# A change to a kernel

A Trainium2 kernel in Tile. Each change is traced through the code before it is run; then its result is given, and at the end why.

## The inputs

From the reference program:

~~~python
kernel_name = 'mk_adj_preln_d1_adj_512_d36d89'
def setup_inputs(seed: int = 0):
    np.random.seed(seed)
    _w = jnp.asarray
    def _rec_inputs():
        import jax
        import jax.numpy as jnp
        _gk = jax.random.key(seed)
        x = -0.0002928 + 1 * jax.random.normal(jax.random.fold_in(_gk, 1), (16, 1024, 512), jnp.float32)
        _w = (1.0 + jnp.arange(1024, dtype=jnp.float32)) ** -0.5
        _w = _w / _w.mean()
        _pij = jnp.clip(0.00390625 * _w[:, None] * _w[None, :], 0.0, 1.0)
        _a = jax.random.uniform(jax.random.fold_in(_gk, 2), (1024, 1024)) < _pij
        _a = jnp.logical_or(_a, jnp.eye(1024, dtype=bool))
        _af = _a.astype(jnp.float32)
        adj = _af
        return x, adj
    x, adj = _rec_inputs()
    def _L0_gnn_setup():
        import jax, jax.numpy as jnp
        import numpy as np
        B, N, D = (4, 2048, 512)
        H, HD = (8, 64)
        key = jax.random.key(seed)
        ks = jax.random.split(key, 6)
        x = jax.random.normal(ks[0], (B, N, D), dtype=jnp.float32)
        adj = (jax.random.uniform(ks[1], (N, N)) < 0.1).astype(jnp.float32)
        adj = jnp.maximum(adj, jnp.eye(N, dtype=jnp.float32))
        s = 0.02
        Wq = jax.random.normal(ks[2], (D, H * HD), dtype=jnp.float32) * s
        Wk = jax.random.normal(ks[3], (D, H * HD), dtype=jnp.float32) * s
        Wv = jax.random.normal(ks[4], (D, H * HD), dtype=jnp.float32) * s
        bq = jnp.zeros((H * HD,), dtype=jnp.float32)
        bk = jnp.zeros((H * HD,), dtype=jnp.float32)
        bv = jnp.zeros((H * HD,), dtype=jnp.float32)
        return {'x': x, 'adj': adj, 'Wq': Wq, 'bq': bq, 'Wk': Wk, 'bk': bk, 'Wv': Wv, 'bv': bv}
    _L0_gnn_all = _L0_gnn_setup()
    _L0_gnn_in = {k: v for k, v in _L0_gnn_all.items() if k in ('Wq', 'bq', 'Wk', 'bk', 'Wv', 'bv', )}
    del _L0_gnn_all
    return {
        "x": x,
        "adj": adj,
        "L0_gnn_Wq": _L0_gnn_in["Wq"],
        "L0_gnn_bq": _L0_gnn_in["bq"],
        "L0_gnn_Wk": _L0_gnn_in["Wk"],
        "L0_gnn_bk": _L0_gnn_in["bk"],
        "L0_gnn_Wv": _L0_gnn_in["Wv"],
        "L0_gnn_bv": _L0_gnn_in["bv"],
    }
~~~

## The kernel

This version passes the check below. Lines that stand in the diff are not repeated here, as marked.

~~~python
from contextlib import ExitStack
import concourse.bass as bass
import concourse.tile as tile
from concourse import mybir
from concourse.bass import ts
# ... lines 6 to 12 stand in the diff
AX = mybir.AxisListType
P = 128
H = 8
HD = 64
EPS = 1e-5
# ... lines 18 to 250 stand in the diff
    NT, NH, DC = N // P, N // 512, D // P
    TH = NT // NH
    with ExitStack() as ctx:
        pool = lambda name, bufs=1, **k: ctx.enter_context(tc.tile_pool(name=name, bufs=bufs, **k))
        const = pool("g_const")
        one = pool("g_one")
        work = pool("g_work", 2)
        ps = pool("g_ps", 2, space=bass.MemoryType.PSUM)
        ident = const.tile([P, P], F32, tag="ident", name="g_ident")
        make_identity(nc, ident)
        minus_half = const.tile([P, 1], F32, tag="mhalf", name="g_minus_half")
        nc.gpsimd.memset(minus_half, -0.5)
        W, bias = {}, {}
        for name, w, vec in (("k", Wk, bk), ("q", Wq, bq), ("v", Wv, bv)):
            W[name] = const.tile([P, DC, H * HD], F32, tag="w" + name, name="g_w" + name)
            nc.sync.dma_start(W[name], w.rearrange("(c p) n -> p c n", p=P))
            if name == "v":
                bias[name] = const.tile([P, H * HD], F32, tag="bv", name="g_bv_rows")
                src = bass.AP(tensor=vec.tensor, offset=vec.offset, ap=[[0, P], [1, H * HD]])
            else:
                bias[name] = const.tile([P, DC], F32, tag="b" + name, name=f"g_b{name}_cols")
                src = vec.rearrange("(c p) -> p c", p=P)
            nc.sync.dma_start(bias[name], src)
        mask = const.tile([P, NT, N], F32, tag="mask", name="g_mask")
        for t in range(NT):
            nc.sync.dma_start(mask[:, t, :], adj[ts(t, P), :])
            nc.vector.tensor_scalar(mask[:, t, :], mask[:, t, :], 0.0, BIG, op0=ALU.is_equal, op1=ALU.mult)
        with tc.For_i(0, B, 1) as b:
            X = one.tile([P, NT, D], F32, tag="x", name="g_x")
            nc.sync.dma_start(X, x[bass.ds(b, 1), :, :].rearrange("o (t p) d -> p (o t) d", p=P))
            HT = one.tile([P, DC, N], F32, tag="hT", name="g_hT")
            for t in range(NT):
                st = work.tile([P, nc.vector.BN_STATS_DIM], F32, tag="st", name=f"g_st_{t}")
                mv = work.tile([P, nc.vector.BN_AGGR_DIM], F32, tag="mv", name=f"g_mv_{t}")
                rstd = work.tile([P, 1], F32, tag="rstd", name=f"g_rstd_{t}")
                nc.vector.bn_stats(st, X[:, t, :])
                nc.vector.bn_aggr(mv, st)
                nc.vector.tensor_scalar_add(rstd, mv[:, 1:2], EPS)
                nc.gpsimd.tensor_tensor(rstd, rstd, minus_half, ALU.pow)
                hn = work.tile([P, D], F32, tag="hn", name=f"g_hn_{t}")
                nc.vector.tensor_scalar(hn, X[:, t, :], mv[:, 0:1], rstd, op0=ALU.subtract, op1=ALU.mult)
                pt = ps.tile([P, DC, P], F32, tag="a", name=f"g_pht_{t}")
                for c in range(DC):
                    nc.tensor.transpose(pt[:, c, :], hn[:, ts(c, P)], ident)
                nc.scalar.activation(HT[:, :, ts(t, P)], pt, AF.Relu)
            QT = one.tile([P, DC, N], F32, tag="qT", name="g_qT")
            KT = one.tile([P, DC, N], F32, tag="kT", name="g_kT")
            V = one.tile([P, NT, H * HD], F32, tag="v", name="g_v")
            for name, dst in (("q", QT), ("k", KT)):
                for p in range(DC):
                    for hf in range(NH):
                        acc = ps.tile([P, 512], F32, tag="a", name=f"g_p{name}_{p}_{hf}")
                        for c in range(DC):
                            nc.tensor.matmul(acc, W[name][:, c, ts(p, P)], HT[:, c, ts(hf, 512)], start=(c == 0), stop=(c == DC - 1))
                        d, bcol = dst[:, p, ts(hf, 512)], bias[name][:, p : p + 1]
                        if name == "q":
                            nc.vector.tensor_scalar(d, acc, bcol, -(HD**-0.5), op0=ALU.add, op1=ALU.mult)
                        else:
                            nc.scalar.activation(d, acc, AF.Identity, bias=bcol)
            for t in range(NT):
                acc = ps.tile([P, 512], F32, tag="a", name=f"g_pv_{t}")
                for c in range(DC):
                    nc.tensor.matmul(acc, HT[:, c, ts(t, P)], W["v"][:, c, :], start=(c == 0), stop=(c == DC - 1))
                nc.vector.tensor_add(V[:, t, :], acc, bias["v"])
            for it in range(NT):
                inv = work.tile([P, H], F32, tag="sum", name=f"g_sum_{it}")
                o = work.tile([P, D], F32, tag="o", name=f"g_o_{it}")
                for h in range(H):
                    p, rows = h // 2, slice((h % 2) * HD, (h % 2) * HD + HD)
                    sc = ps.tile([P, NH, 512], F32, tag="s", name=f"g_s_{it}_{h}", bufs=1)
                    for hf in range(NH):
                        nc.tensor.matmul(sc[:, hf, :], QT[rows, p, ts(it, P)], KT[rows, p, ts(hf, 512)], start=True, stop=True)
                    s = work.tile([P, N], F32, tag="S", name=f"g_S_{it}_{h}")
                    nmax = work.tile([P, 1], F32, tag="nmax", name=f"g_nmax_{it}_{h}")
                    nc.vector.tensor_tensor_reduce(
                        s, sc.rearrange("p a b -> p (a b)"), mask[:, it, :], 1.0, 3.0e38, ALU.add, ALU.min, nmax
                    )
                    nc.scalar.activation(s, s, AF.Exp, bias=nmax, scale=-1.0, accum_out=inv[:, h : h + 1])
                    pt = work.tile([P, NT, P], F32, tag="PT", name=f"g_PT_{it}_{h}")
                    for g in range(NT // 4):
                        pp = ps.tile([P, 4, P], F32, tag="a", name=f"g_pt_{it}_{h}_{g}")
                        for j in range(4):
                            nc.tensor.transpose(pp[:, j, :], s[:, ts(4 * g + j, P)], ident)
                        nc.vector.tensor_copy(pt[:, 4 * g : 4 * g + 4, :], pp)
                    po = ps.tile([P, HD], F32, tag="o", name=f"g_po_{it}_{h}")
                    for t in range(NT):
                        nc.tensor.matmul(po, pt[:, t, :], V[:, t, ts(h, HD)], start=(t == 0), stop=(t == NT - 1))
                    nc.vector.tensor_copy(o[:, ts(h, HD)], po)
                nc.vector.reciprocal(inv, inv)
                nc.vector.tensor_mul(
                    o.rearrange("p (h d) -> p h d", h=H),
                    o.rearrange("p (h d) -> p h d", h=H),
                    inv[:, :, None].to_broadcast([P, H, HD]),
# ... lines 344 to 364 stand in the diff
    ctx: ExitStack,
    tc: tile.TileContext,
    x: bass.AP,
    adj: bass.AP,
    Wq: bass.AP,
    bq: bass.AP,
    Wk: bass.AP,
    bk: bass.AP,
    Wv: bass.AP,
    bv: bass.AP,
    out: bass.AP,
# ... lines 376 to 386 stand in the diff
_INS = ["x", "adj", "L0_gnn_Wq", "L0_gnn_bq", "L0_gnn_Wk", "L0_gnn_bk", "L0_gnn_Wv", "L0_gnn_bv"]
_OUTS = [((16, 1024, 512), "float32")]
def kernel(**inputs):
    import numpy as _np
    import concourse.bacc as _bacc
    import concourse.tile as _tile
    from concourse import mybir as _mybir
    from concourse.bass_utils import run_bass_kernel_spmd as _run
    nc = _bacc.Bacc("TRN2", target_bir_lowering=False, num_devices=1)
    arrays, args = {}, []
    for name in _INS:
        a = _np.ascontiguousarray(inputs[name])
        arrays[f"in_{name}_dram"] = a
        args.append(nc.dram_tensor(f"in_{name}_dram", a.shape, _mybir.dt.from_np(a.dtype), kind="ExternalInput").ap())
    for i, (shape, dtype) in enumerate(_OUTS):
        dt = _mybir.dt.from_np(_np.dtype(dtype))
        args.append(nc.dram_tensor(f"out_{i}_dram", shape, dt, kind="ExternalOutput").ap())
    with _tile.TileContext(nc) as tc:
        gnn_attention_kernel(tc, *args)
    r = _run(nc, [arrays], core_ids=[0])
    got = tuple(r.results[0][f"out_{i}_dram"] for i in range(len(_OUTS)))
    return got[0]
~~~

## The check

Each version is built for the chip and then run in the instruction-level simulator with its race detector on. The run must end, and the outputs must be finite and agree with the reference within bounds. A version can fail by a data race, a semaphore race, a deadlock, NaN or inf, wrong values, a read of memory that it has not written, or a refusal by the build. The simulator fills memory that was never written with NaN and refuses most reads of bytes that still belong to an earlier tile. Tile gives a tile its slot at its first write; tiles of one tag take their slots in the order in which the code first writes them, while other ready work may be reordered; a deadlock over slots is found when the kernel is built.

## Change 1, to the kernel above

~~~diff
--- before.py
+++ after.py
@@ -6,7 +6,6 @@
 from concourse.masks import make_identity
 from concourse._compat import with_exitstack
 F32 = mybir.dt.float32
-BF16 = mybir.dt.bfloat16
 I32 = mybir.dt.int32
 AF = mybir.ActivationFunctionType
 ALU = mybir.AluOpType
@@ -18,233 +17,362 @@
 BIG = 1e9
 SUM_MAX = 2.0**40
 SUM_MIN = 2.0**-30
-def main_path(tc, x, adj, Wq, bq, Wk, bk, Wv, bv, out, sums):
+CAPS = (11, 8, 6, 5, 4, 4, 3, 2)
+PIECE = 5
+PIECES = 17
+LIST = CAPS[0] + PIECE * PIECES
+UNITS = ((0, 0, 6), (-1, 0, 5), (0, 6, 5), (1, 0, 4), (1, 4, 4), (2, 0, 6), (3, 0, 5), (4, 0, 4), (5, 0, 4), (6, 0, 3), (7, 0, 2))
+UMAX = max(n for _, _, n in UNITS)
+SLOTS = sum(n for _, _, n in UNITS)
+def main_path(tc, x, adj, Wq, bq, Wk, bk, Wv, bv, out, sums, cover):
     nc = tc.nc
     B, N, D = x.shape
     NT = N // P
-    NH = N // 512
-    TH = NT // NH
     DC = D // P
-    ITS = DC * NH
+    NU = len(UNITS)
+    x_rows = x.rearrange("b n d -> (b n) d")
+    out_rows = out.rearrange("b n d -> (b n) d")
+    on = bass.IndirectOffsetOnAxis
     with ExitStack() as ctx:
         pool = lambda name, bufs=1, **k: ctx.enter_context(tc.tile_pool(name=name, bufs=bufs, **k))
         const = pool("const")
-        xpool = pool("xpool", 4)
-        hpool = pool("hpool", 4)
-        kqpool = pool("kqpool", 2)
-        vpool = pool("vpool", 2)
-        ppool = pool("ppool", 12)
-        apool = pool("apool", 2)
+        xpool = pool("xpool", 14)
+        hpool = pool("hpool", 2)
+        htpool = pool("htpool", 12)
+        kvpool = pool("kvpool", 3)
+        gpool = pool("gpool", 3)
         work = pool("work", 2)
         small = pool("small", 4)
+        wpool = pool("wpool", 3)
+        dram = pool("dram", 3, space=bass.MemoryType.DRAM)
         psum = bass.MemoryType.PSUM
-        ps_s = pool("ps_s", 2, space=psum)
-        ps_o = pool("ps_o", 1, space=psum)
+        ps_h = pool("ps_h", 1, space=psum)
+        ps_kv = pool("ps_kv", 2, space=psum)
+        ps_q = pool("ps_q", 2, space=psum)
         ps_a = pool("ps_a", 2, space=psum)
-        X, HT, Q, K, V = {}, {}, {}, {}, {}
-        def load_x(b, t):
-            X[b, t] = xpool.tile([P, D], F32, tag="x", name=f"x_{b}_{t}")
-            nc.sync.dma_start(X[b, t], x[b, ts(t, P), :])
-        for t in range(2):
-            load_x(0, t)
+        ps_n = pool("ps_n", 1, space=psum)
+        def adj_tile(name):
+            return gpool.tile([P, 4, N], F32, tag="g", name=name)
+        adj_a = [adj_tile(f"adj_{g}") for g in range(NT // 4)]
+        for t in range(NT):
+            nc.sync.dma_start(adj_a[t // 4][:, t % 4, :], adj[ts(t, P), :])
         ident = const.tile([P, P], F32, tag="ident", name="ident")
         make_identity(nc, ident)
-        ones = const.tile([P, HD], F32, tag="ones", name="ones")
-        nc.gpsimd.memset(ones, 1.0)
         minus_half = const.tile([P, 1], F32, tag="mhalf", name="minus_half")
         nc.gpsimd.memset(minus_half, -0.5)
+        rows = gpool.tile([P, 5, N], F32, tag="g", name="rows")
+        iota, key_row, rank_row, from_end, junk = (rows[:, k, :] for k in range(5))
+        nc.gpsimd.iota(iota, pattern=[[1, N]], base=0, channel_multiplier=0, allow_small_or_imprecise_dtypes=True)
+        place = const.tile([P, NT], F32, tag="place", name="place")
+        nc.gpsimd.iota(place, pattern=[[P, NT]], base=0, channel_multiplier=1, allow_small_or_imprecise_dtypes=True)
+        below = const.tile([P, P], F32, tag="below", name="below")
+        nc.vector.tensor_scalar(below, iota[:, :P], place[:, 0:1], None, op0=ALU.is_gt)
         W = {}
         bias = {}
-        for name, w, vec in (("k", Wk, bk), ("q", Wq, bq), ("v", Wv, bv)):
+        for name, w, vec in (("k", Wk, bk), ("v", Wv, bv), ("q", Wq, bq)):
             W[name] = const.tile([P, DC, H * HD], F32, tag="w" + name, name="w" + name)
             nc.sync.dma_start(W[name], w.rearrange("(c p) n -> p c n", p=P))
-            if name == "v":
-                bias[name] = const.tile([P, H * HD], F32, tag="bv", name="bv_rows")
-                src = bass.AP(tensor=vec.tensor, offset=vec.offset, ap=[[0, P], [1, H * HD]])
-            else:
-                bias[name] = const.tile([P, DC], F32, tag="b" + name, name=f"b{name}_cols")
-                src = vec.rearrange("(c p) -> p c", p=P)
-            nc.sync.dma_start(bias[name], src)
-        mask = const.tile([P, NT, N], BF16, tag="mask", name="mask")
-        def make_mask(qt):
-            row = ppool.tile([P, N], F32, tag="p", name=f"adj_{qt}")
-            nc.sync.dma_start(row, adj[ts(qt, P), :])
-            nc.vector.tensor_scalar(row, row, 0.0, -BIG * HD**0.5, op0=ALU.is_equal, op1=ALU.mult)
-            for g in range(NT // 4):
-                pt = ps_a.tile([P, 4, P], F32, tag="acc", name=f"pmask_{qt}_{g}")
+            bias[name] = const.tile([P, H * HD], F32, tag="b" + name, name=f"b{name}_rows")
+            nc.sync.dma_start(bias[name], bass.AP(tensor=vec.tensor, offset=vec.offset, ap=[[0, P], [1, H * HD]]))
+        degree = const.tile([P, NT], F32, tag="degree", name="degree")
+        key = const.tile([P, NT], F32, tag="key", name="key")
+        rank = const.tile([P, NT], F32, tag="rank", name="rank")
+        perm_f = const.tile([P, NT], F32, tag="perm_f", name="perm_f")
+        perm = const.tile([P, NT], I32, tag="perm", name="perm")
+        for t in range(NT):
+            nc.vector.tensor_scalar(
+                junk, adj_a[t // 4][:, t % 4, :], 0.0, None, op0=ALU.not_equal, op1=ALU.add, accum_out=degree[:, t : t + 1]
+            )
+        nc.vector.scalar_tensor_tensor(key, degree, float(N), place, op0=ALU.mult, op1=ALU.subtract)
+        def as_row(row, col, name):
+            for half in range(2):
+                pt = ps_q.tile([P, 4, P], F32, tag="q", name=f"p_{name}_{half}")
                 for j in range(4):
-                    nc.tensor.transpose(pt[:, j, :], row[:, ts(4 * g + j, P)], ident)
-                nc.scalar.copy(mask[:, 4 * g : 4 * g + 4, ts(qt, P)], pt)
-        def norm(b, t):
+                    t = 4 * half + j
+                    nc.tensor.transpose(pt[:, j, :], col[:, t : t + 1].to_broadcast([P, P]), ident)
+                nc.scalar.copy(row[:, ts(half, 512)], pt.rearrange("p j q -> p (j q)"))
+        as_row(key_row, key, "key_row")
+        for t in range(NT):
+            nc.vector.tensor_scalar(
+                junk, key_row, key[:, t : t + 1], None, op0=ALU.is_gt, op1=ALU.add, accum_out=rank[:, t : t + 1]
+            )
+        as_row(rank_row, rank, "rank_row")
+        for t in range(NT):
+            nc.vector.scalar_tensor_tensor(
+                junk, rank_row, place[:, t : t + 1], iota, op0=ALU.is_equal, op1=ALU.mult, accum_out=perm_f[:, t : t + 1]
+            )
+            nc.vector.tensor_copy(perm[:, t : t + 1], perm_f[:, t : t + 1])
+        X, HN, HT, KV, ST = {}, {}, {}, {}, {}
+        def load_x(n):
+            b, t = divmod(n, NT)
+            X[n] = xpool.tile([P, D], F32, tag="x", name=f"x_{b}_{t}")
+            nc.gpsimd.indirect_dma_start(
+                out=X[n][:], out_offset=None, in_=x_rows, in_offset=on(ap=perm[:, t : t + 1], axis=0), element_offset=b * N * D
+            )
+        def stats(n):
+            b, t = divmod(n, NT)
             st = small.tile([P, nc.vector.BN_STATS_DIM], F32, tag="st", name=f"st_{b}_{t}")
             mv = small.tile([P, nc.vector.BN_AGGR_DIM], F32, tag="mv", name=f"mv_{b}_{t}")
             rstd = small.tile([P, 1], F32, tag="rstd", name=f"rstd_{b}_{t}")
-            shift = small.tile([P, 1], F32, tag="shift", name=f"shift_{b}_{t}")
-            nc.vector.bn_stats(st, X[b, t])
+            nc.vector.bn_stats(st, X[n])
             nc.vector.bn_aggr(mv, st)
             nc.vector.tensor_scalar_add(rstd, mv[:, 1:2], EPS)
             nc.gpsimd.tensor_tensor(rstd, rstd, minus_half, ALU.pow)
+            ST[n] = mv, rstd
+        def norm(n):
+            b, t = divmod(n, NT)
+            mv, rstd = ST.pop(n)
+            shift = small.tile([P, 1], F32, tag="shift", name=f"shift_{b}_{t}")
             nc.vector.scalar_tensor_tensor(shift, mv[:, 0:1], -1.0, rstd, op0=ALU.mult, op1=ALU.mult)
-            nc.scalar.activation(X[b, t], X[b, t], AF.Relu, bias=shift, scale=rstd)
-        def flip(b, t):
-            hf, tt = divmod(t, TH)
-            if tt == 0:
-                HT[b, hf] = hpool.tile([P, DC, 512], F32, tag="hT", name=f"hT_{b}_{hf}")
-            pt = ps_a.tile([P, DC, P], F32, tag="acc", name=f"pht_{b}_{t}")
-            hn = X.pop((b, t))
+            HN[n] = hpool.tile([P, D], F32, tag="h", name=f"h_{b}_{t}")
+            nc.scalar.activation(HN[n], X[n], AF.Relu, bias=shift, scale=rstd)
+        def flip(n):
+            b, t = divmod(n, NT)
+            hn = HN.pop(n)
+            pt = ps_h.tile([P, DC, P], F32, tag="pht", name=f"pht_{b}_{t}")
             for c in range(DC):
                 nc.tensor.transpose(pt[:, c, :], hn[:, ts(c, P)], ident)
-            nc.scalar.copy(HT[b, hf][:, :, ts(tt, P)], pt)
-        def proj_k(b, p, hf):
-            if hf == 0:
-                K[b, p] = kqpool.tile([P, N], F32, tag="k", name=f"kT_{b}_{p}")
-            acc = ps_a.tile([P, 512], F32, tag="acc", name=f"pk_{b}_{p}_{hf}")
+            HT[n] = htpool.tile([P, DC, P], F32, tag="hT", name=f"hT_{b}_{t}")
+            nc.scalar.copy(HT[n], pt)
+        def project(pt, name, n):
             for c in range(DC):
-                nc.tensor.matmul(acc, W["k"][:, c, ts(p, P)], HT[b, hf][:, c, :], start=(c == 0), stop=(c == DC - 1))
-            nc.scalar.activation(K[b, p][:, ts(hf, 512)], acc, AF.Identity, bias=bias["k"][:, p : p + 1])
-        def proj_q(b, p, hf):
-            Q[b, p, hf] = kqpool.tile([P, 512], F32, tag="q", name=f"qT_{b}_{p}_{hf}", bufs=3)
-            acc = ps_a.tile([P, 512], F32, tag="acc", name=f"pq_{b}_{p}_{hf}")
-            for c in range(DC):
-                nc.tensor.matmul(acc, W["q"][:, c, ts(p, P)], HT[b, hf][:, c, :], start=(c == 0), stop=(c == DC - 1))
-            nc.vector.tensor_scalar(Q[b, p, hf], acc, bias["q"][:, p : p + 1], None, op0=ALU.add)
-        def proj_v(b, t):
+                nc.tensor.matmul(pt, HT[n][:, c, :], W[name][:, c, :], start=(c == 0), stop=(c == DC - 1))
+        def proj_kv(n):
+            b, t = divmod(n, NT)
             if t == 0:
-                V[b] = vpool.tile([P, NT, H * HD], F32, tag="v", name=f"v_{b}")
-            hf, tt = divmod(t, TH)
-            acc = ps_a.tile([P, 512], F32, tag="acc", name=f"pv_{b}_{t}")
-            for c in range(DC):
-                nc.tensor.matmul(acc, HT[b, hf][:, c, ts(tt, P)], W["v"][:, c, :], start=(c == 0), stop=(c == DC - 1))
-            nc.vector.tensor_add(V[b][:, t, :], acc, bias["v"])
-        PR, ACC, OT, RS, XR = {}, {}, {}, {}, {}
-        def where(i):
-            b, j = divmod(i, ITS)
-            return b, j // NH, j % NH
-        def scores(i, kt):
-            b, p, qh = where(i)
-            ps = ps_s.tile([P, 2, 512], F32, tag="s", name=f"ps_{i}_{kt}")
-            for r in range(2):
-                rows = slice(r * HD, r * HD + HD)
-                nc.tensor.matmul(ps[:, r, :], K[b, p][rows, ts(kt, P)], Q[b, p, qh][rows, :], start=True, stop=True)
-            pr = PR[i, kt] = ppool.tile([P, 2, 512], F32, tag="p", name=f"p_{i}_{kt}")
-            m = mask[:, kt, ts(qh, 512)]
-            nc.vector.tensor_tensor(pr, ps, m[:, None, :].to_broadcast([P, 2, 512]), ALU.add)
-            nc.scalar.activation(pr, pr, AF.Exp, scale=HD**-0.5)
-            if kt == 1:
-                ACC[i] = apool.tile([P, 2, 512], F32, tag="a", name=f"a_{i}")
-                nc.gpsimd.tensor_tensor(ACC[i], PR[i, 0], pr, ALU.add)
-            elif kt > 1:
-                nc.gpsimd.tensor_tensor(ACC[i], ACC[i], pr, ALU.add)
-        def weighted_sum(i):
-            b, p, qh = where(i)
-            po = ps_o.tile([P, 512], F32, tag="o", name=f"po_{i}")
-            for kt in range(NT):
-                pr = PR.pop((i, kt))
-                for r in range(2):
-                    rows = slice(r * HD, r * HD + HD)
-                    nc.tensor.matmul(
-                        po[rows, :],
-                        V[b][:, kt, p * P + r * HD : p * P + r * HD + HD],
-                        pr[:, r, :],
-                        start=(kt == 0),
-                        stop=(kt == NT - 1),
-                    )
-            pr_sum = ps_o.tile([P, 512], F32, tag="r", name=f"pr_{i}")
-            acc = ACC.pop(i)
-            for r in range(2):
-                rows = slice(r * HD, r * HD + HD)
-                nc.tensor.matmul(pr_sum[rows, :], ones, acc[:, r, :], start=True, stop=True)
-            OT[i] = work.tile([P, 512], F32, tag="ot", name=f"ot_{i}")
-            nc.scalar.copy(OT[i], po)
-            RS[i] = work.tile([P, 512], F32, tag="rs", name=f"rs_{i}")
-            nc.scalar.copy(RS[i], pr_sum)
-            XR[i] = work.tile([P, TH, P], F32, tag="xr", name=f"xr_{i}")
-            nc.sync.dma_start(XR[i], rows_of(x, i))
-        def rows_of(a, i):
-            b, p, qh = where(i)
-            return a[b, ts(qh, 512), ts(p, P)].rearrange("(t q) d -> q t d", q=P)
-        def finish(i):
-            pt = ps_a.tile([P, TH, P], F32, tag="acc", name=f"prt_{i}")
-            rs = RS.pop(i)
-            for t in range(TH):
-                nc.tensor.transpose(pt[:, t, :], rs[:, ts(t, P)], ident)
-            s = sums[:, i, :]
-            nc.vector.tensor_scalar(s.rearrange("q (t r) -> q t r", r=2), pt[:, :, 0:P:HD], 2.0**-60, None, op0=ALU.max)
-            inv = small.tile([P, 2 * TH], F32, tag="inv", name=f"inv_{i}")
+                KV[b] = dram.tile([N, 2 * D], F32, tag="kv", name=f"kv_{b}")
+            kv = kvpool.tile([P, 2, D], F32, tag="kvt", name=f"kvt_{b}_{t}")
+            for j, name in enumerate("kv"):
+                pt = ps_kv.tile([P, D], F32, tag="pkv", name=f"p{name}_{b}_{t}")
+                project(pt, name, n)
+                nc.vector.tensor_tensor(kv[:, j, :], pt, bias[name], ALU.add)
+            nc.sync.dma_start(KV[b][ts(t, P), :], kv.rearrange("p j d -> p (j d)"))
+        spot = const.tile([P, SLOTS], F32, tag="spot", name="spot")
+        index = const.tile([P, SLOTS], I32, tag="index", name="index")
+        mask = const.tile([P, SLOTS], F32, tag="mask", name="mask")
+        first_col = {}
+        col = 0
+        for tile_, first, count in UNITS:
+            first_col[tile_, first] = col
+            col += count
+        owner = const.tile([P, P], F32, tag="owner", name="owner")
+        owner_t = const.tile([P, P], F32, tag="owner_t", name="owner_t")
+        def spread(t, found):
+            for tile_, first, count in UNITS:
+                if tile_ == t:
+                    c = first_col[t, first]
+                    nc.vector.tensor_copy(spot[:, c : c + count], found[:, first : first + count])
+        def make_lists():
+            nc.vector.tensor_scalar(from_end, rank_row, -1.0, float(N), op0=ALU.mult, op1=ALU.add)
+            adj_p = [adj_tile(f"adj_sorted_{g}") for g in range(NT // 4)]
+            for t in range(NT):
+                row = adj_p[t // 4][:, t % 4, :]
+                nc.gpsimd.indirect_dma_start(out=row, out_offset=None, in_=adj, in_offset=on(ap=perm[:, t : t + 1], axis=0))
+                nc.vector.scalar_tensor_tensor(row, row, 0.0, from_end, op0=ALU.not_equal, op1=ALU.mult)
+                if t:
+                    found = small.tile([P, 8], F32, tag="found", name=f"found_{t}")
+                    nc.vector.max(found, row)
+                    spread(t, found)
+            row = adj_p[0][:, 0, :]
+            found = const.tile([P, LIST + 1], F32, tag="found0", name="found_0")
+            for k in range(LIST // 8):
+                nc.vector.max(found[:, ts(k, 8)], row)
+                if k < LIST // 8 - 1:
+                    nc.vector.match_replace(row, found[:, ts(k, 8)], row, 0.0)
+            spread(0, found)
+            rest = found[:, CAPS[0] : LIST]
+            flag = small.tile([P, PIECES], F32, tag="flag", name="flag")
+            count = small.tile([P, 1], F32, tag="count", name="count")
+            nc.vector.tensor_scalar(
+                flag, rest.rearrange("p (c k) -> p c k", k=PIECE)[:, :, 0], 0.0, None, op0=ALU.is_gt, op1=ALU.add, accum_out=count
+            )
+            before = ps_n.tile([P, 1], F32, tag="n", name="p_before")
+            nc.tensor.matmul(before, below, count, start=True, stop=True)
+            begin = found[:, LIST : LIST + 1]
+            nc.vector.tensor_copy(begin, before)
+            end = small.tile([P, 1], F32, tag="end", name="end")
+            nc.vector.tensor_tensor(end, begin, count, ALU.add)
+            nc.vector.tensor_scalar(owner, iota[:, :P], end, None, op0=ALU.is_lt)
+            nc.vector.scalar_tensor_tensor(owner, iota[:, :P], begin, owner, op0=ALU.is_ge, op1=ALU.mult)
+            p_ot = ps_h.tile([P, P], F32, tag="pht", name="p_owner_t")
+            nc.tensor.transpose(p_ot, owner, ident)
+            nc.scalar.copy(owner_t, p_ot)
+            width = LIST + 1 - CAPS[0]
+            p_list = ps_n.tile([P, width], F32, tag="n", name="p_list")
+            nc.tensor.matmul(p_list, owner, found[:, CAPS[0] : LIST + 1], start=True, stop=True)
+            part = small.tile([P, 1], F32, tag="part", name="part")
+            nc.vector.tensor_tensor(part, place[:, 0:1], p_list[:, width - 1 : width], ALU.subtract)
+            pick = small.tile([P, PIECES], F32, tag="pick", name="pick")
+            nc.vector.tensor_scalar(pick, iota[:, :PIECES], part, None, op0=ALU.is_equal)
+            picked = small.tile([P, PIECES, PIECE], F32, tag="picked", name="picked")
+            nc.vector.tensor_tensor(
+                picked,
+                p_list[:, : PIECES * PIECE].rearrange("p (c k) -> p c k", k=PIECE),
+                pick[:, :, None].to_broadcast([P, PIECES, PIECE]),
+                ALU.mult,
+            )
+            c = first_col[-1, 0]
+            nc.vector.tensor_reduce(spot[:, c : c + PIECE], picked.rearrange("p c k -> p k c"), AX.X, ALU.add)
+            at = small.tile([P, SLOTS], F32, tag="at", name="at")
+            nc.vector.tensor_scalar(at, spot, -1.0, float(N), op0=ALU.mult, op1=ALU.add)
+            nc.vector.tensor_scalar(index, at, float(N - 1), None, op0=ALU.min)
+            nc.vector.tensor_scalar(mask, spot, 0.0, -BIG * HD**0.5, op0=ALU.is_equal, op1=ALU.mult)
+            used = small.tile([P, SLOTS], F32, tag="used", name="used")
+            nc.vector.tensor_scalar(used, spot, 0.0, None, op0=ALU.is_gt, op1=ALU.add, accum_out=cover[:, 0:1])
+            nc.vector.tensor_reduce(cover[:, 1:2], degree, AX.X, ALU.add)
+        Q, G, WT, ACC = {}, {}, {}, {}
+        def queries(b, t):
+            pt = ps_q.tile([P, D], F32, tag="q", name=f"pq_{b}_{t}")
+            if t >= 0:
+                project(pt, "q", b * NT + t)
+                HT.pop(b * NT + t)
+            else:
+                nc.tensor.matmul(pt, owner, Q[b, 0], start=True, stop=True)
+                Q[b, t] = pt
+                return
+            if t == 0:
+                q = Q[b, t] = work.tile([P, D], F32, tag="q0", name=f"q0_{b}")
+            else:
+                q = Q[b, t] = pt
+            nc.vector.tensor_tensor(q, pt, bias["q"], ALU.add)
+        def gather(i):
+            b, u = divmod(i, NU)
+            t, first, count = UNITS[u]
+            c = first_col[t, first]
+            G[i] = gpool.tile([P, UMAX, 2, D], F32, tag="g", name=f"g_{b}_{u}")
+            for s in range(count):
+                nc.gpsimd.indirect_dma_start(
+                    out=G[i][:, s].rearrange("p j d -> p (j d)"),
+                    out_offset=None,
+                    in_=KV[b][:],
+                    in_offset=on(ap=index[:, c + s : c + s + 1], axis=0),
+                )
+        def score(i):
+            b, u = divmod(i, NU)
+            t, first, count = UNITS[u]
+            c = first_col[t, first]
+            k = G[i][:, :count, 0, :]
+            nc.vector.tensor_tensor(k, k, Q[b, t][:, None, :].to_broadcast([P, count, D]), ALU.mult)
+            if first == 0:
+                WT[b, t] = wpool.tile([P, CAPS[t] if t >= 0 else PIECE, H], F32, tag="w" if t else "w0", name=f"w_{b}_{t}")
+            w = WT[b, t][:, first : first + count, :]
+            nc.vector.tensor_reduce(w, k.rearrange("p s (h d) -> p s h d", h=H), AX.X, ALU.add)
+            nc.vector.tensor_tensor(w, w, mask[:, c : c + count, None].to_broadcast([P, count, H]), ALU.add)
+            nc.scalar.activation(w, w, AF.Exp, scale=HD**-0.5)
+        ON_ACT = ()
+        def weigh(i):
+            b, u = divmod(i, NU)
+            t, first, count = UNITS[u]
+            v = G[i][:, :count, 1, :].rearrange("p s (h d) -> p s h d", h=H)
+            w = WT[b, t][:, first : first + count, :]
+            if u in ON_ACT:
+                for s in range(count):
+                    for h in range(H):
+                        nc.scalar.mul(v[:, s, h, :], v[:, s, h, :], w[:, s, h : h + 1])
+            else:
+                nc.vector.tensor_tensor(v, v, w[:, :, :, None].to_broadcast([P, count, H, HD]), ALU.mult)
+        BY_REDUCE = (1,)
+        def add_up(i):
+            b, u = divmod(i, NU)
+            t, first, count = UNITS[u]
+            v = G.pop(i)[:, :count, 1, :]
+            home = max(t, 0)
+            units = [k for k, (t_, _, _) in enumerate(UNITS) if max(t_, 0) == home]
+            if u == units[0]:
+                ACC[b, home] = ps_a.tile([P, D], F32, tag="acc", name=f"acc_{b}_{home}")
+            acc = ACC[b, home]
+            if u in BY_REDUCE:
+                r = work.tile([P, D], F32, tag="r", name=f"r_{b}_{u}")
+                nc.vector.tensor_reduce(r, v.rearrange("p s d -> p d s"), AX.X, ALU.add)
+                terms = [r]
+            else:
+                terms = [v[:, s, :] for s in range(count)]
+            for k, term in enumerate(terms):
+                nc.tensor.matmul(
+                    acc,
+                    owner_t if t < 0 else ident,
+                    term,
+                    start=(u == units[0] and k == 0),
+                    stop=(u == units[-1] and k == len(terms) - 1),
+                )
+        def finish(b, t):
+            s = sums[:, b * NT + t, :]
+            nc.vector.tensor_reduce(s, WT.pop((b, t)).rearrange("p s h -> p h s"), AX.X, ALU.add)
+            if t == 0:
+                more = small.tile([P, H], F32, tag="more", name=f"more_{b}")
+                nc.vector.tensor_reduce(more, WT.pop((b, -1)).rearrange("p s h -> p h s"), AX.X, ALU.add)
+                pt = ps_n.tile([P, H], F32, tag="n", name=f"p_more_{b}")
+                nc.tensor.matmul(pt, owner_t, more, start=True, stop=True)
+                nc.vector.tensor_tensor(s, s, pt, ALU.add)
+            inv = small.tile([P, H], F32, tag="inv", name=f"inv_{b}_{t}")
             nc.vector.reciprocal(inv, s)
-            pt = ps_a.tile([P, TH, P], F32, tag="acc", name=f"pot_{i}")
-            ot = OT.pop(i)
-            for t in range(TH):
-                nc.tensor.transpose(pt[:, t, :], ot[:, ts(t, P)], ident)
-            o = work.tile([P, TH, P], F32, tag="o", name=f"o_{i}")
+            o = work.tile([P, D], F32, tag="o", name=f"o_{b}_{t}")
             nc.vector.tensor_mul(
-                o.rearrange("q t (r d) -> q (t r) d", r=2),
-                pt.rearrange("q t (r d) -> q (t r) d", r=2),
-                inv[:, :, None].to_broadcast([P, 2 * TH, HD]),
-            )
-            nc.gpsimd.tensor_tensor(o, o, XR.pop(i), ALU.add)
-            nc.sync.dma_start(rows_of(out, i), o)
-        def fillers(i):
-            b, p, qh = where(i)
-            j = i % ITS
-            nb, np_ = (b, p + 1) if p + 1 < DC else (b + 1, 0)
-            groups = []
-            if qh == 0:
-                groups.append((proj_q, b, p, 1))
-                if nb < B:
-                    groups += [(proj_k, nb, np_, 0), (proj_k, nb, np_, 1)]
-            else:
-                if nb < B:
-                    groups.append((proj_q, nb, np_, 0))
-                if b + 1 < B:
-                    groups += [(proj_v, b + 1, j - 1), (proj_v, b + 1, j)]
-            out = [[], [], [], []]
-            for place, g in zip((0, 2, 3), groups):
-                out[place].append(g)
-            if i:
-                out[1].append((weighted_sum, i - 1))
-                out[2].append((finish, i - 1))
-            flips = {0: (0, 1), 1: (2,), 2: (3,), 3: (4,), 4: (5,), 5: (6, 7)}
-            if b + 1 < B:
-                for n, t in enumerate(flips.get(j, ())):
-                    out[0 if n == 0 else 3].insert(0, (flip, b + 1, t))
-                for t in ((2, 3), (4,), (5,), (6,), (7,), ())[j] if j < 6 else ():
-                    out[1].append((load_norm, b + 1, t))
-            if j == 6 and b + 2 < B:
-                out[1] += [(load_norm, b + 2, 0)]
-            if j == 7 and b + 2 < B:
-                out[1] += [(load_norm, b + 2, 1)]
-            return out
-        def load_norm(b, t):
-            load_x(b, t)
-            norm(b, t)
-        for t in range(NT):
-            if t >= 2:
-                load_x(0, t)
-            norm(0, t)
-            flip(0, t)
-        for t in range(TH):
-            make_mask(t)
-        proj_k(0, 0, 0)
-        proj_k(0, 0, 1)
-        proj_q(0, 0, 0)
-        for t in range(TH, NT):
-            make_mask(t)
-        for t in range(NT):
-            proj_v(0, t)
-        if B > 1:
-            load_norm(1, 0)
-            load_norm(1, 1)
-        total = B * ITS
-        for i in range(total):
-            fill = fillers(i)
-            for quarter in range(4):
-                scores(i, 2 * quarter)
-                scores(i, 2 * quarter + 1)
-                for f, *a in fill[quarter]:
-                    f(*a)
-        weighted_sum(total - 1)
-        finish(total - 1)
+                o.rearrange("p (h d) -> p h d", h=H),
+                ACC.pop((b, t)).rearrange("p (h d) -> p h d", h=H),
+                inv[:, :, None].to_broadcast([P, H, HD]),
+            )
+            nc.gpsimd.tensor_tensor(o, o, X.pop(b * NT + t), ALU.add)
+            nc.gpsimd.indirect_dma_start(
+                out=out_rows, out_offset=on(ap=perm[:, t : t + 1], axis=0), in_=o[:], in_offset=None, element_offset=b * N * D
+            )
+        tiles = B * NT
+        done = [0]
+        def ahead(n):
+            if n + 4 < tiles:
+                load_x(n + 4)
+            if n + 2 < tiles:
+                stats(n + 2)
+            if n + 1 < tiles:
+                flip(n + 1)
+            proj_kv(n)
+            if n + 2 < tiles:
+                norm(n + 2)
+        def go_ahead(target):
+            while done[0] < min(tiles, target):
+                ahead(done[0])
+                done[0] += 1
+        for n in range(min(4, tiles)):
+            load_x(n)
+        for n in range(min(2, tiles)):
+            stats(n)
+            norm(n)
+        flip(0)
+        make_lists()
+        LEAD = 2
+        with tc.manual_schedule(engines={mybir.EngineType.PE, mybir.EngineType.DVE, mybir.EngineType.Activation, mybir.EngineType.Pool}):
+            go_ahead(NT + LEAD)
+            total = B * NU
+            gather(0)
+            gather(1)
+            queries(0, 0)
+            passed = 0
+            for i in range(total):
+                b, u = divmod(i, NU)
+                if u == 0:
+                    passed = 0
+                passed += UNITS[u][2]
+                score(i)
+                if i:
+                    weigh(i - 1)
+                go_ahead(NT * (b + 1) + LEAD + NT * passed // SLOTS)
+                if i + 1 < total:
+                    nb, nu = divmod(i + 1, NU)
+                    nt = UNITS[nu][0]
+                    if (nb, nt) not in Q:
+                        queries(nb, nt)
+                if i:
+                    add_up(i - 1)
+                if i + 2 < total:
+                    gather(i + 2)
+                if i:
+                    pb, pu = divmod(i - 1, NU)
+                    home = max(UNITS[pu][0], 0)
+                    if pu == NU - 1 or max(UNITS[pu + 1][0], 0) != home:
+                        finish(pb, home)
+            weigh(total - 1)
+            add_up(total - 1)
+            finish(B - 1, NT - 1)
 def general_path(tc, x, adj, Wq, bq, Wk, bk, Wv, bv, out):
     nc = tc.nc
     B, N, D = x.shape
@@ -344,21 +472,25 @@
                 )
                 nc.vector.tensor_add(o, o, X[:, it, :])
                 nc.sync.dma_start(out[bass.ds(b, 1), ts(it, P), :].rearrange("o p d -> p (o d)"), o)
-def all_rows_fine(tc, pool, sums, count):
+def all_rows_fine(tc, pool, sums, cover, count):
     nc = tc.nc
     flat = sums.rearrange("p i s -> p (i s)")
-    both = pool.tile([P, 2], F32, tag="c_both", name="c_both")
+    both = pool.tile([P, 4], F32, tag="c_both", name="c_both")
     nc.vector.tensor_reduce(both[:, 0:1], flat, AX.X, ALU.add)
     nc.vector.tensor_reduce(both[:, 1:2], flat, AX.X, ALU.min)
     nc.vector.tensor_scalar(both[:, 0:1], both[:, 0:1], SUM_MAX, None, op0=ALU.is_lt)
     nc.vector.tensor_scalar(both[:, 1:2], both[:, 1:2], SUM_MIN, None, op0=ALU.is_gt)
+    nc.vector.tensor_copy(both[:, 2:4], cover)
     ones = pool.tile([P, 1], F32, tag="c_ones", name="c_ones")
     nc.gpsimd.memset(ones, 1.0)
     with tc.tile_pool(name="c_ps", bufs=1, space=bass.MemoryType.PSUM) as ps:
-        n = ps.tile([1, 2], F32, tag="n", name="c_n")
+        n = ps.tile([1, 4], F32, tag="n", name="c_n")
         nc.tensor.matmul(n, ones, both, start=True, stop=True)
+        got = pool.tile([1, 4], F32, tag="c_got", name="c_got")
+        nc.vector.tensor_copy(got, n)
+        nc.vector.tensor_tensor(got[:, 2:3], got[:, 2:3], got[:, 3:4], ALU.subtract)
         total = pool.tile([1, 1], F32, tag="c_total", name="c_total")
-        nc.vector.tensor_reduce(total, n, AX.X, ALU.add)
+        nc.vector.tensor_reduce(total, got[:, 0:3], AX.X, ALU.add)
         nc.vector.tensor_scalar(count, total, 2.0 * P, None, op0=ALU.is_equal)
 @with_exitstack
 def gnn_attention_kernel(
@@ -376,11 +508,12 @@
 ):
     B, N, D = x.shape
     keep = ctx.enter_context(tc.tile_pool(name="keep", bufs=1))
-    sums = keep.tile([P, B * (D // P) * (N // 512), 2 * (512 // P)], F32, tag="sums", name="sums")
-    main_path(tc, x, adj, Wq, bq, Wk, bk, Wv, bv, out, sums)
+    sums = keep.tile([P, B * (N // P), H], F32, tag="sums", name="sums")
+    cover = keep.tile([P, 2], F32, tag="cover", name="cover")
+    main_path(tc, x, adj, Wq, bq, Wk, bk, Wv, bv, out, sums, cover)
     fine = keep.tile([1, 1], I32, tag="fine", name="fine")
     with tc.tile_pool(name="c_sb", bufs=1) as pool:
-        all_rows_fine(tc, pool, sums, fine)
+        all_rows_fine(tc, pool, sums, cover, fine)
     ok = tc.nc.values_load(fine, min_val=0, max_val=1)
     with tc.If(ok == 0):
         general_path(tc, x, adj, Wq, bq, Wk, bk, Wv, bv, out)
~~~

### Trace

**Step 1. The diff in order.**
- Header: `BF16` goes. New `CAPS`, `PIECE`, `LIST` = 11 + 85 = 96, `UNITS` (11 units), `UMAX` = 6, `SLOTS` = 48.
- Pools: `xpool` 14, `hpool` 2, `htpool` 12, `kvpool` 3, `gpool` 3, `work` 2, `small` 4, `wpool` 3, a DRAM pool of 3, and five PSUM pools of 1+2+2+2+1.
- Setup: degree, key, rank and `perm` are computed; rows of `x` are gathered by `perm`.
- `make_lists`: `spot`, `index`, `mask`, `owner`, `owner_t`, `cover`.
- K and V go to DRAM `KV[b]` and are gathered per slot. `score`, `weigh`, `add_up` and `finish` follow.
- The main loop stands inside `tc.manual_schedule` for PE, DVE, Activation and Pool.
- `all_rows_fine` checks four columns; `sums` becomes [P, 128, 8].

**Step 2. Space.** PSUM takes 1+2+2+2+1 = 8 banks, each tile at most 2 KiB, so it fits exactly. SBUF bytes per partition: const about 33984, x 28672, h 4096, hT 24576, kv 12288, g 3 × 24576 = 73728, work 12288, small about 4992, w about 1824, keep about 4160. The sum is about 200608, against about 208 KiB usable (the Trainium skill's SBUF page). It fits by roughly 12 KiB.

**Step 3. Permutation.** `key` is degree × 1024 − place, unique and below 2^24. `rank` counts larger keys. `as_row` transposes a broadcast column, so `row[:, t*128+q]` equals `col[q, t]`. `perm_f` sums iota where the rank equals the place, if `accum_out` is a sum there; the printed lines do not show that. With a sum, `perm` is the sorted order.

**Step 4. Lists.** Is every column of `found` written? Twelve maxima fill 0..95, and `begin` fills 96. Is every column of `spot` written? Columns 6..10 come from the `picked` reduction and the others from `spread`; together they make 48. Unused slots have `at` = 1024, which `ALU.min` turns into 1023, within the 1024 rows of `KV[b]`. Unused pieces have a zero `p_list`, hence spot 0 and a mask of −8e9, which exp turns into 0. `below[k,m]` = m > k gives the exclusive prefix. These close.

**Step 5. The guard.** Per partition the two flags sum to 128 each in `n`, and covered minus degree is 0 when all edges fit, giving 256 = 2P. Otherwise `general_path` overwrites the output. The logic closes.

**Step 6. `gpool` slots.** The order is adj_0, adj_1, rows, adj_sorted_0, adj_sorted_1, g_0. The first two are released after `degree`, and `rows` after `pick`, all before the manual block. In the loop, `gather(i + 2)` follows `add_up(i - 1)`, so units i, i+1 and i+2 are held: three slots. This closes.

**Step 7. `htpool`, 12 slots.** `flip(n + 1)` makes HT[n+1]; `queries` reads HT last, after `proj_kv`. After `go_ahead(NT + LEAD)` = 10 trips, HT[0..10] exist, 11 tiles. `queries(0, 0)` ends HT[0]. At i = 0 the target is 11 and HT[11] is made: 1..11 live. At i = 2 the target is 12: 1..12 live, exactly 12; then `queries(0, 1)` ends HT[1]. At i = 3 the target is 13: 2..13 live, again 12. This closes for these trips.

**Step 8. `xpool`, 14 slots.** How long does each X live? `stats` and `norm` read it, and the last reader is `nc.gpsimd.tensor_tensor(o, o, X.pop(b * NT + t), ALU.add)` in `finish`. Norm writes into a separate `HN[n]`, so X stays held until `finish`.

Loads: `for n in range(min(4, tiles)): load_x(n)` makes X[0..3]. `go_ahead(10)` runs `ahead(0)` to `ahead(9)`, each with `load_x(n + 4)`: X[4..13]. Fourteen tiles now live and all slots are full. No `finish` has been issued.

**Step 9. The next load.** At i = 0: `passed` = 6, and the target is 8·1 + 2 + (8·6 // 48) = 11. `done[0]` is 10, so `ahead(10)` runs and calls `load_x(14)`, since 14 < 128. Its first write is a `nc.gpsimd.indirect_dma_start` and needs a fifteenth slot.

When is X[0] released? `finish(pb, home)` runs for home 0 when `pu` = 2, since `UNITS[3]` is the first with home 1. That is i = 3, at the end of the trip. Its read of X[0] is a Pool instruction written after the Pool instruction of `load_x(14)`.

**Step 10. Can the finish overtake the load?** Ordinary Tile code may reorder ready work. Here the block is `tc.manual_schedule(engines={... PE, ... DVE, ... Activation, ... Pool})`, which by its name and argument keeps the written order on those four engines. Pool reaches the load of X[14] first and cannot give it a slot until X[0]'s reader has run, and that reader stands behind it on Pool.

Could a separate treatment of the DMA issue rescue it? At i = 2, `passed` = 16 gives the target 12. At i = 3, `passed` = 20 gives 10 + 160 // 48 = 13, so `ahead(12)` runs `stats(14)`, a DVE `bn_stats` of X[14]. This is written before `finish(0, 0)`, whose `tensor_reduce`, `reciprocal` and `tensor_mul` are also on DVE. The Pool add needs `o` from that multiply. So the cycle also closes through DVE: `stats(14)` waits for X[14], X[14] waits for X[0]'s release, and that release waits for DVE work behind `stats(14)`.

**Step 11. Size of the shortage.** By the end of trip i = 3 the loads reach X[16], with X[0] still unread by `finish`. Seventeen tiles would be live against 14 slots. No timing changes that count.

**Step 12. Remaining places.** `KV` is in the DRAM pool of 3; batch b is read while b+1 is written, so two suffice. `w0` and `w` tags have three buffers each: at the start of tile 2 the live `w` tiles are those of tiles −1, 1 and 2 at most, and −1 ends with tile 0. PSUM tag `q` holds the q of one later tile plus the one just projected, and `Q[b, -1]` is last read at unit 1. These close. `Q[b, 0]` sits in SBUF as the operand of the `owner` matmul, which is legal.

**Step 13. Weighing.** The accumulator meaning in step 3 is open but would show only in a run. The `xpool` cycle is fixed by counts: 14 live tiles, a fifteenth demanded at the first unit, and the first release written three units later on the same ordered engine, with a second cycle through DVE. A slot deadlock is found at build, before any value is computed. The forecast is a deadlock; the remaining doubt is whether the manual schedule really holds the written order.

Verdict before the run: it deadlocks (chance of passing: 10 in 100).

### Result

The version deadlocked.

~~~text
DeadlockException: Deadlock detected!
Tile x_1_6_774 (needed by I-777, InstDMACopy from kernel.py::109) is waiting for a slot of tag 'x' of pool 'xpool' (bufs=14); all of that tag's slots are held by x_0_0_206, x_0_1_210, x_0_2_214, x_0_3_218, x_0_4_365, x_0_5_402, x_0_6_438, x_0_7_474, x_1_0_510, x_1_1_546, x_1_2_582, x_1_3_618, x_1_4_654, x_1_5_691.
If the tiles on a line above must be live at the same time, raise bufs= for their tag or give some of them another tag.
  line 537, in kernel: with _tile.TileContext(nc) as tc:
~~~

## Trying a fix

Steps 8 to 11 found it: x_1_6 is X[14], the fourteen listed holders are X[0] to X[13], unfinished. Live X peaks at 18 at unit 5, beyond step 11's seventeen. Step 7 stops early: HT reaches 13 at unit 4. Raise both counts.

~~~diff
--- before.py
+++ after.py
@@ -37,7 +37,7 @@
         pool = lambda name, bufs=1, **k: ctx.enter_context(tc.tile_pool(name=name, bufs=bufs, **k))
         const = pool("const")
-        xpool = pool("xpool", 14)
+        xpool = pool("xpool", 18)
         hpool = pool("hpool", 2)
-        htpool = pool("htpool", 12)
+        htpool = pool("htpool", 13)
         kvpool = pool("kvpool", 3)
         gpool = pool("gpool", 3)
~~~

At unit 5 of a batch, 8b + 19 X tiles are loaded and 8b + 1 finished, so 18 slots cover the peak; other units need at most 17. HT needs 13 at units 4 and 5. The five added tiles of 2048 bytes bring about 200608 to 210848, against about 208 KiB. That thin margin is the new risk, beside values not yet computed, such as the accumulator sums. The counts close, so a pass is likely. Chance of passing: 80 in 100.

The patched version passed the check.

The run confirms that `bufs` of 18 and 13 end the slot deadlock and still fit SBUF; the patched version was not run on a chip. The patch cures the fault for the check. It spends more SBUF and gives up no load lead. The `htpool` line was not tested alone, and nothing shows that it was needed. Shortening `load_x(n + 4)` with its prologue would not do alone: `stats(n + 2)` keeps the load at `n + 2` or further ahead, and that still leaves 16 X tiles live at unit 5 against 14 slots.

## Why change 1 failed

The rule is the one stated under "The check": a tile takes its slot at its first write, and Tile finds a slot deadlock while building. A load therefore cannot wait for a release that stands behind it on the same ordered engine.

Before the change, `flip` popped and last read each X, and `weighted_sum` fetched the residual rows again into `XR`, so an X slot came free without waiting for `finish`.

On a chip. The build stops while the instructions are being ordered, so no program exists and nothing reaches a chip.

The trace in hindsight. Steps 8 and 9 decided it.

Step 12's ground for "so two suffice" is false: batch b of `KV` is still read when b+2 begins to be written. At i = 8, `passed` = 43 gives the target 8 + 2 + 344 // 48 = 17. `ahead(16)` creates KV[2] before `gather(10)`, the last gather of batch 0, so three are live in the written order. A DRAM pool of 2 was not run.

Step 7's twelve is not the peak, but its thirteenth tile closes no cycle that shows: at i = 4 the waiting copy is on Activation, and the releasing `queries(0, 2)` is on PE and does not wait for that copy. Twelve slots with the larger `xpool` were not run.

Step 10 read the meaning of `manual_schedule` from its name; the message fits it. Step 3's doubt about `accum_out` is not settled by the pass of the patched version alone, since `general_path` overwrites the output whenever the guard fails and could hide a wrong `perm`.

To carry over. When a change prefetches tiles ahead of a consumer in a fixed engine order, count the tiles live at each load, from the prologue to the first release and at the peak, against `bufs`. Where the slots are too few, see whether the release stands behind the waiting write, or behind other work that waits for it; only then is it a deadlock.
